# A change to a kernel

A Trainium2 kernel in raw Bass. Each change is traced through the code before it is run; then its result is given, and at the end why.

## The inputs

From the reference program:

~~~python
kernel_name = 'mk_hybrid_d1_jaxref_r4_18c4ee'
~~~

The reference program's inputs, by name, type and shape:

~~~text
L0_attn_a_x: float32 [16, 512, 256]
L0_attn_a_Wq: float32 [256, 256]
L0_attn_a_Wk: float32 [256, 256]
L0_attn_a_Wv: float32 [256, 256]
L0_attn_a_Wo: float32 [256, 256]
L0_attn_b_Wq: float32 [256, 256]
L0_attn_b_bq: float32 [256]
L0_attn_b_Wk: float32 [256, 256]
L0_attn_b_bk: float32 [256]
L0_attn_b_Wv: float32 [256, 256]
L0_attn_b_bv: float32 [256]
L0_attn_b_Wf: float32 [16, 256]
L0_attn_b_bf: float32 [16]
L0_attn_b_Wo: float32 [256, 256]
L0_attn_b_bo: float32 [256]
L0_ffn_router_w: float32 [64, 256]
L0_ffn_w_gate: float32 [64, 256, 192]
L0_ffn_w_up: float32 [64, 256, 192]
L0_ffn_w_down: float32 [64, 192, 256]
L0_ffn_ws_gate_up: float32 [256, 384]
L0_ffn_ws_down: float32 [192, 256]
~~~

## The kernel

This version passes the check below. Parts that the changes do not touch are left out, as marked.

~~~python
import numpy as np
def wait(eng, sem, value):
    if not isinstance(value, int) or value > 0:
        eng.wait_ge(sem, value)
def passed_by(eng, passed):
    eng.sem_inc(passed, 1)
def walk(eng, total, trip, look_back, stages):
    deepest = max(lag for lag, _ in stages)
    lead = trip * -(-(deepest + look_back) // trip)
    def step(s, k, peeled):
        for lag, stage in stages:
            if not peeled or 0 <= s - lag < total:
# ... lines 13 to 22 left out
def attention_project(nc, dram, x_in, wq, wk, wv, const, ahead):
# ... lines 24 to 28 left out
    P, D, H, DK = 128, 256, 16, 16
    TPB, TRIP = 4, 8
    S = TPB * P
    SEQS = 16
    TILES = SEQS * TPB
    HALF = DK // 2
    with ExitStack() as ctx:
        def sb(name, shape, dt=fp32):
            return ctx.enter_context(nc.sbuf_tensor("a1_" + name, shape, dt))
# ... lines 38 to 104 left out
        def _(pool):
# ... lines 106 to 108 left out
            def inverse_deviation(n, k):
# ... lines 110 to 124 left out
            walk(pool, TILES, TRIP, TRIP, [(0, inverse_deviation), (4, rotated), (7, split)])
        @block.vector
        def _(dve):
# ... lines 128 to 147 left out
            def rotate(n, k):
# ... lines 149 to 153 left out
                heads = ps_qk[u][:].rearrange("p (h d) -> p h d", d=DK)
                turned = rot_sin[:, u, :].rearrange("p (h d) -> p h d", d=DK)
                cos_b = cos[:, j, :].rearrange("p (o d) -> p o d", o=1).to_broadcast([P, 2 * H, DK])
                nc.vector.tensor_tensor(rot_cos[:, u, :].rearrange("p (h d) -> p h d", d=DK), heads, cos_b, ALU.mult)
                for part in range(2):
                    dims = slice(part * HALF, (part + 1) * HALF)
                    sin_b = sin[:, j, dims].rearrange("p (o d) -> p o d", o=1).to_broadcast([P, 2 * H, HALF])
                    last = nc.vector.tensor_tensor(turned[:, :, dims], heads[:, :, 1 - part::2], sin_b, ALU.mult)
# ... lines 162 to 231 left out
def attention_mix(nc, dram, x_in, x_out, const):
# ... lines 233 to 237 left out
    P, D, H, DK, S = 128, 256, 16, 16, 512
# ... lines 239 to 245 left out
    HALF = H // 2
    VW = 2 * DK
    L_TURN, L_MSPLIT, L_S, L_PV, L_OCOPY, L_OTURN, L_ONORM = 1, 2, 12, 17, 18, 19, 20
    L_ATT = L_ONORM + 1
    with ExitStack() as ctx:
        def sb(name, shape, dt=fp32):
            return ctx.enter_context(nc.sbuf_tensor("a2_" + name, shape, dt))
# ... lines 253 to 320 left out
        def _(sp):
            def load_qk(b, u, f):
                wait(sp, s_ready, 2 * (H * (b - 2) + HALF * (f + 1)))
                heads = slice(f * HALF, (f + 1) * HALF)
                for tiles, parts_of, half in ((qs, Q_PARTS, 0), (ks, K_PARTS, 2)):
                    for slot, part in enumerate(parts_of):
                        src = dram["parts"][b, 4 * part + half + f].rearrange("(h d) t -> d h t", d=DK)
                        sp.dma_start(tiles[u][slot * DK:(slot + 1) * DK, heads, :], src).then_inc(qk_loaded[u][f], 16)
            def load_m(b, u, f):
                wait(sp, m_low, 2 * b + f + 1)
                wait(sp, m_high, 2 * b + f + 1)
                heads = slice(f * HALF, (f + 1) * HALF)
                for part in range(2):
                    sp.dma_start(qs[u][K_MAX + part:K_MAX + part + 1, heads, :], m_parts[:, f, part, :]).then_inc(m_loaded[f], 16)
# ... lines 335 to 476 left out
        def _(dve):
# ... lines 478 to 495 left out
            def normalise(n, step):
# ... lines 497 to 500 left out
                heads = ps_w[:].rearrange("p t (j w) -> p t j w", w=VW)
                nc.vector.reciprocal(rden[:, group % 2], heads[:, :, :, DK]).then_inc(rden_done, 1)
# ... lines 503 to 505 left out
                over = rden[:, group % 2].rearrange("p t (j o) -> p t j o", o=1).to_broadcast([P, QT, 4, DK])
                nc.vector.tensor_tensor(dst, heads[:, :, :, 0:DK], over, ALU.mult).then_inc(o_normed, 1)
# ... lines 508 to 521 left out
        def _(act):
# ... lines 523 to 529 left out
            def exponentials(n, step):
# ... lines 531 to 533 left out
                for half in range(2):
                    act.wait_ge(s_ready, n.count(2 * PERIOD, 2 * n.k + half + 1))
                    nc.scalar.activation(probs[:, group % 2, n.h % 4, 2 * half:2 * half + 2, :], ps_s[half][:], ACT.Exp,
# ... lines 537 to 553 left out
def moe_route(nc, tag, dram, x_in, const):
# ... lines 555 to 559 left out
    P, D, T, E, B = 128, 256, 8192, 64, 4
# ... lines 561 to 563 left out
    with ExitStack() as ctx:
        def sb(name, shape, dt=fp32):
            return ctx.enter_context(nc.sbuf_tensor(f"{tag}r_" + name, shape, dt))
# ... lines 567 to 628 left out
        def _(pool):
# ... lines 630 to 633 left out
            def inverse_deviation(n, k):
# ... lines 635 to 639 left out
            walk(pool, TILES, B, B, [(0, inverse_deviation)])
# ... lines 641 to 688 left out
        def _(act):
# ... lines 690 to 698 left out
            def exponential(n, k):
                act.wait_ge(logit_done, n + 1)
                wait(act, picked_done, n - B + 1)
                nc.scalar.activation(expd[:, k, :], logit[:, k, :], ACT.Exp).then_inc(exp_done, 1)
# ... lines 703 to 733 left out
def moe_shared(nc, tag, x_out, const):
# ... lines 735 to 739 left out
    P, D, T, E, SF, CAP = 128, 256, 8192, 64, 192, 128
    SR = SF - P
    S = 512
# ... lines 743 to 746 left out
        def sb(name, shape, dt=fp32):
            return ctx.enter_context(nc.sbuf_tensor(f"{tag}s_" + name, shape, dt))
# ... lines 749 to 869 left out
def moe_experts(nc, tag, dram, x_out, w_gate, w_up, w_down, const):
# ... lines 871 to 875 left out
    P, D, T, E, F, B = 128, 256, 8192, 64, 192, 8
# ... lines 877 to 879 left out
        def sb(name, shape, dt=fp32):
            return ctx.enter_context(nc.sbuf_tensor(f"{tag}e_" + name, shape, dt))
# ... lines 882 to 967 left out
            walk(act, E, B, B, [(2, copy_x), (3, silu)])
        @block.vector
        def _(dve):
            def hidden(e, k):
                u = k % 2
                dve.wait_ge(silu_done, e + 1)
                wait(dve, y_ready, e - 1)
                nc.vector.tensor_tensor(hT[0:FR, u, 0, :], act_g[0:FR, u, 0, :], ps_h[u][FR:P, 1, :], ALU.mult)
                nc.vector.tensor_tensor(hT[FR:P, u, 0, :], act_g[FR:P, u, 0, :], ps_h[u][0:FR, 2, :], ALU.mult)
                nc.vector.tensor_tensor(hT[0:FR, u, 1, :], act_g[0:FR, u, 1, :], ps_h[u][FR:P, 2, :], ALU.mult).then_inc(h_done, 1)
            def weigh(e, k):
                u = k % 2
                dve.wait_ge(y_ready, e + 1)
                wait(dve, scattered, 16 * (e - B + 1))
                nc.vector.tensor_scalar(y[:, k, :], ps_y[u][:], xg[:, k, bass.ds(e + D, 1)], None, ALU.mult).then_inc(y_done, 1)
            walk(dve, E, B, B, [(3, hidden), (4, weigh)])
def forget_attention(nc, x_in, x_out, const):
    import concourse.bass as bass
    from concourse import mybir
    from contextlib import ExitStack
    fp32, bf16 = mybir.dt.float32, mybir.dt.bfloat16
    ALU, ACT, AX = mybir.AluOpType, mybir.ActivationFunctionType, mybir.AxisListType
    P, D, H, DK, B = 128, 256, 16, 16, 8
    STEPS, COLS, GROUPS = 16, 8, 64
    SG = 4
    VB = 12
    VW = 2 * DK
    VF = D + H
    ROWS, HALVES, PAIR = 4, 2, 2
    HOLD = 18
    FAR, NO_EXP = -1e30, -1e4
    TERMS = 3
    L_NORM, L_TURN, L_VF, L_LOGS, L_FEED, L_PHI, L_UPTO, L_EXPAND, L_S, L_PV, L_OUT, L_ADD = 1, 2, 3, 4, 6, 7, 8, 10, 11, 12, 13, 14
    def place(h):
        return h % 8 // PAIR * 4 + h // 8 * PAIR + h % PAIR
    with ExitStack() as ctx:
        def sb(name, shape, dt=fp32):
            return ctx.enter_context(nc.sbuf_tensor("b_" + name, shape, dt))
        def pb(name, shape, dt=fp32):
            return ctx.enter_context(nc.psum_tensor("b_" + name, shape, dt))
        def sem(name):
            return nc.alloc_semaphore("b_" + name)
        w_qk = sb("w_qk", [P, 2, 2 * D])
        w_vf = sb("w_vf", [P, 2, VF])
        w_o = sb("w_o", [P, 2, D])
        w_rows, f_rows = const["b_w_rows"], const["b_f_rows"]
        b_qk, b_vf, b_o = const["b_qk"], const["b_vf"], const["b_o"]
        ident = const["ident_sb"]
        later = const["later_sb"]
        upto = const["upto_sb"]
        own = const["own_sb"]
        head_rows = const["head_rows_sb"]
        minus_half = sb("minus_half", [P, 1])
        eps = sb("eps", [P, 1])
        odd_even = sb("odd_even", [P, PAIR])
        minus_b = sb("minus_b", [P, 4])
        plus_one = sb("plus_one", [P, 4])
        far = sb("far", [P, PAIR])
        no_exp = sb("no_exp", [P, PAIR])
        q_plus_one = sb("q_plus_one", [P, HALVES, PAIR])
        first_row = sb("first_row", [P, 1])
        first_rows = sb("first_rows", [P, P], bf16)
        b_rest = sb("b_rest", [P, VF + D])
        b_terms = sb("b_terms", [P, VF + D], bf16)
        den_row = sb("den_row", [P, 1])
        den_eps = sb("den_eps", [P, 1])
        xt = sb("xt", [P, HOLD, D])
        stats = sb("stats", [P, 2, 6])
        mean_var = sb("mean_var", [P, 4, 2])
        var_eps = sb("var_eps", [P, 2, 1])
        rstd = sb("rstd", [P, 4, 1])
        xn = sb("xn", [P, 4, D])
        xnT = sb("xnT", [P, 2, 2, SG * P])
        e_qk = sb("e_qk", [P, 2, PAIR, SG * P])
        r_qk = sb("r_qk", [P, 2, SG * P])
        q_bd = sb("q_bd", [P, 2, HALVES, SG, PAIR, P])
        kT = sb("kT", [P, 2, HALVES, SG * P])
        v_aug = sb("v_aug", [P, VB, H, VW])
        z_f = sb("z_f", [P, 2, SG, H])
        low_f = sb("low_f", [P, 2, SG, H])
        abs_f = sb("abs_f", [P, 2, SG, H])
        log_f = sb("log_f", [P, 2, SG, H])
        log_upto = sb("log_upto", [P, 2, H, STEPS])
        decay = sb("decay", [P, 2, H, STEPS])
        spread = sb("spread", [P, 2, H, STEPS, COLS])
        weight = sb("weight", [P, 2, H, P])
        o_sb = sb("o_sb", [P, 2, 4 * P])
        den = sb("den", [P, 2, H])
        att = sb("att", [P, 2, D])
        attT = sb("attT", [P, 2, 2, P])
        xo = sb("xo", [P, B, D])
        ps_p = pb("ps_p", [P, SG * P])
        ps_a = pb("ps_a", [P, SG * P])
        ps_s = [pb(f"ps_s{u}", [P, HALVES, PAIR * P]) for u in range(ROWS)]
        ps_o = pb("ps_o", [P, 4, P])
        ps_w = pb("ps_w", [P, 4, P])
        setup, masks_done, w_turned, w_copied = (sem(n) for n in ("setup", "masks_done", "w_turned", "w_copied"))
        x_loaded = [sem(f"x_loaded{k}") for k in range(HOLD)]
        stored = [sem(f"stored{k}") for k in range(B)]
        (stats_done, mv_done, ve_done, rstd_done, xn_done, x_turned, xnT_done, vf_ready, v_copied, f_copied, p_ready, r_done, e_done, phi_done,
         low_done, abs_done, f_exp_done, f_log_done, log_done, upto_done, sums_ready, decay_done, spread_done, s_ready, weight_done,
         o_ready, o_copied, o_turned, den_done, att_done, att_turned, attT_done, out_ready, added) = (sem(n) for n in (
             "stats_done", "mv_done", "ve_done", "rstd_done", "xn_done", "x_turned", "xnT_done", "vf_ready", "v_copied", "f_copied",
             "p_ready", "r_done", "e_done", "phi_done", "low_done", "abs_done", "f_exp_done", "f_log_done", "log_done", "upto_done", "sums_ready",
             "decay_done", "spread_done", "s_ready", "weight_done", "o_ready", "o_copied", "o_turned", "den_done", "att_done",
             "att_turned", "attT_done", "out_ready", "added"))
        block = ctx.enter_context(nc.Block())
        def group_rows(t, n):
            return t.rearrange("(s c) d -> s c d", s=STEPS)[:, bass.ds(n * COLS, COLS), :]
        def in_turn(stages):
            for s in range(GROUPS + max(lag for lag, _ in stages)):
                for lag, stage in stages:
                    if 0 <= s - lag < GROUPS:
                        stage(s - lag)
        @block.sync
        def _(sp):
            def load(n):
                wait(sp, added, n - HOLD + 1)
                sp.dma_start(xt[:, n % HOLD, :], group_rows(x_in, n)).then_inc(x_loaded[n % HOLD], 16)
            def store(n):
                sp.wait_ge(added, n + 1)
                sp.dma_start(group_rows(x_out, n), xo[:, n % B, :]).then_inc(stored[n % B], 16)
            in_turn([(0, load), (HOLD - 1, store)])
            for k in range(B):
                sp.wait_ge(stored[k], 16 * GROUPS // B)
        @block.gpsimd
        def _(pool):
            nc.gpsimd.memset(minus_half[:], -0.5).then_inc(setup, 1)
            nc.gpsimd.memset(eps[:], 1e-5).then_inc(setup, 1)
            nc.gpsimd.memset(v_aug[:], 0.0).then_inc(setup, 1)
            pool.wait_ge(setup, 3)
            nc.gpsimd.memset(v_aug[:, :, :, DK:DK + 1], 1.0).then_inc(setup, 1)
            def inverse_deviation(n):
                pool.wait_ge(mv_done, n + 1)
                nc.gpsimd.tensor_tensor(var_eps[:, n % 2], mean_var[:, n % 4, 1:2], eps[:], ALU.add).then_inc(ve_done, 1)
                pool.wait_ge(ve_done, n + 1)
                wait(pool, xn_done, n - 3)
                nc.gpsimd.tensor_tensor(rstd[:, n % 4], var_eps[:, n % 2], minus_half[:], ALU.pow).then_inc(rstd_done, 1)
            def log_gates(n):
                pool.wait_ge(log_done, n // SG + 1)
                wait(pool, sums_ready, n - 1)
                nc.gpsimd.tensor_tensor(log_upto[:, n % 2], log_f[:, n // SG % 2, n % SG, :].rearrange("p (h o) -> p h o", o=1).to_broadcast([P, H, STEPS]),
                                        upto[:].rearrange("p (o t) -> p o t", o=1).to_broadcast([P, H, STEPS]), ALU.mult).then_inc(upto_done, 1)
            def expand(r):
                def stage(n):
                    if r == 0:
                        pool.wait_ge(decay_done, n + 1)
                    wait(pool, weight_done, ROWS * (n - 2) + r + 1)
                    heads = slice(4 * r, 4 * r + 4)
                    nc.gpsimd.tensor_tensor(spread[:, n % 2, heads].rearrange("p h t c -> p (h t) c"),
# ... lines 1118 to 1125 stand in the diff
            nc.vector.tensor_reduce(den_row[:], ident[:, DK:P:VW], AX.X, ALU.add).then_inc(masks_done, 1)
            nc.vector.tensor_reduce(first_row[:], ident[:, 0:32 * TERMS:32], AX.X, ALU.add).then_inc(masks_done, 1)
            nc.vector.tensor_scalar(minus_b[:], b_qk[:], -1.0, None, ALU.mult).then_inc(masks_done, 1)
            nc.vector.tensor_scalar(plus_one[:], b_qk[:], 1.0, None, ALU.add).then_inc(masks_done, 1)
            nc.vector.tensor_copy(b_rest[:, 0:D], b_vf[:, 0:D]).then_inc(masks_done, 1)
            nc.vector.tensor_copy(b_rest[:, D:VF].rearrange("p (r h j) -> p r h j", r=ROWS, h=HALVES),
                                  b_vf[:, D:VF].rearrange("p (h r j) -> p r h j", r=ROWS, h=HALVES)).then_inc(masks_done, 1)
            nc.vector.tensor_copy(b_rest[:, VF:], b_o[:]).then_inc(masks_done, 1)
            dve.wait_ge(masks_done, 8)
            nc.vector.tensor_scalar(den_eps[:], den_row[:], 1e-6, None, ALU.mult).then_inc(masks_done, 1)
            nc.vector.tensor_scalar(no_exp[:], odd_even[:], -NO_EXP, NO_EXP, ALU.mult, ALU.add).then_inc(masks_done, 1)
            nc.vector.tensor_scalar(far[:], odd_even[:], -FAR, FAR, ALU.mult, ALU.add).then_inc(masks_done, 1)
            nc.vector.tensor_copy(first_rows[:], first_row[:].to_broadcast([P, P])).then_inc(masks_done, 1)
            nc.vector.tensor_copy(b_terms[:], b_rest[:]).then_inc(masks_done, 1)
            dve.wait_ge(masks_done, 13)
            for half in range(HALVES):
                nc.vector.tensor_scalar(q_plus_one[:, half, :], far[:], plus_one[:, half:half + 1], None, ALU.add).then_inc(masks_done, 1)
            for i in range(TERMS - 1):
                rows = slice(0, 32 * (TERMS - 1 - i))
                dve.wait_ge(masks_done, 13 + (0 if i == 0 else HALVES + 2 * i))
                nc.vector.tensor_tensor(b_rest[rows, :], b_rest[rows, :], b_terms[rows, :], ALU.subtract).then_inc(masks_done, 1)
                dve.wait_ge(masks_done, 13 + HALVES + 2 * i + 1)
                nc.vector.tensor_copy(b_terms[rows, :], b_rest[rows, :]).then_inc(masks_done, 1)
            for i in range(5):
                dve.wait_ge(w_turned, i + 1)
                bank = (ps_o, ps_w)[i % 2]
                if i < 4:
                    dst = (w_qk[:, :, 0:D], w_qk[:, :, D:2 * D], w_vf[:, :, 0:D], w_o[:])[i]
                    nc.vector.tensor_copy(dst, bank[:].rearrange("p (c r) a -> p c (r a)", c=2)).then_inc(w_copied, 1)
                else:
                    for half in range(HALVES):
                        dst = w_vf[:, :, D:VF].rearrange("p c (r h j) -> p c r h j", r=ROWS, h=HALVES)[:, :, :, half, :]
                        last = nc.vector.tensor_copy(dst, bank[:, 0:2, half * 8:half * 8 + 8].rearrange("p c (r j) -> p c r j", j=PAIR))
                    last.then_inc(w_copied, 1)
            def statistics(n):
                dve.wait_ge(x_loaded[n % HOLD], 16 * (n // HOLD + 1))
                nc.vector.bn_stats(stats[:, n % 2, :], xt[:, n % HOLD, :]).then_inc(stats_done, 1)
            def aggregate(n):
                dve.wait_ge(stats_done, n + 1)
                wait(dve, xn_done, n - 3)
                nc.vector.bn_aggr(mean_var[:, n % 4, :], stats[:, n % 2, :]).then_inc(mv_done, 1)
            def normalise(n):
                dve.wait_ge(rstd_done, n + 1)
                wait(dve, x_turned, n - 3)
                nc.vector.tensor_scalar(xn[:, n % 4, :], xt[:, n % HOLD, :], mean_var[:, n % 4, 0:1], rstd[:, n % 4],
                                        ALU.subtract, ALU.mult).then_inc(xn_done, 1)
            def negative_gates(n):
                if n % SG == SG - 1:
                    u = n // SG % 2
                    dve.wait_ge(f_copied, n + 1)
                    nc.vector.tensor_scalar(low_f[:, u], z_f[:, u], 0.0, None, ALU.min).then_inc(low_done, 1)
                    dve.wait_ge(low_done, n // SG + 1)
                    nc.vector.scalar_tensor_tensor(abs_f[:, u], low_f[:, u], 2.0, z_f[:, u], ALU.mult, ALU.subtract).then_inc(abs_done, 1)
            def gate_logs(n):
                if n % SG == SG - 1:
                    u = n // SG % 2
                    dve.wait_ge(f_log_done, n // SG + 1)
                    wait(dve, upto_done, SG * (n // SG - 1))
                    nc.vector.tensor_tensor(log_f[:, u], low_f[:, u], abs_f[:, u], ALU.subtract).then_inc(log_done, 1)
            def features(n):
                sg, blk = n // SG, n % SG
                half = blk % HALVES
                dve.wait_ge(e_done, n + 1)
                wait(dve, s_ready, SG * (sg - 1))
                if blk < HALVES:
                    for j in range(PAIR):
                        last = nc.vector.scalar_tensor_tensor(q_bd[:, sg % 2, half, :, j, :], ps_p[:].rearrange("p (g t) -> p g t", t=P),
                                                              q_plus_one[:, half, j:j + 1], e_qk[:, n % 2, j, :].rearrange("p (g t) -> p g t", t=P),
                                                              ALU.add, ALU.max)
                else:
                    last = nc.vector.scalar_tensor_tensor(kT[:, sg % 2, half, :], ps_p[:], plus_one[:, blk:blk + 1], e_qk[:, n % 2, 0, :], ALU.add, ALU.max)
                last.then_inc(phi_done, 1)
            def weigh(r):
                def stage(n):
                    if r == 0:
                        dve.wait_ge(s_ready, n + 1)
                        wait(dve, o_ready, n - 1)
                    dve.wait_ge(spread_done, ROWS * n + r + 1)
                    heads = slice(4 * r, 4 * r + 4)
                    nc.vector.tensor_tensor(weight[:, n % 2, heads, :], ps_s[r][:].rearrange("p h (j t) -> p (h j) t", t=P),
                                            spread[:, n % 2, heads].rearrange("p h t c -> p h (t c)"), ALU.mult).then_inc(weight_done, 1)
                return stage
            def invert(n):
                dve.wait_ge(o_turned, n + 1)
                nc.vector.reciprocal(den[:, n % 2, :], ps_w[:].rearrange("p i (j w) -> p (i j) w", w=VW)[:, :, DK]).then_inc(den_done, 1)
            def divide(n):
                dve.wait_ge(den_done, n + 1)
                wait(dve, att_turned, n - 1)
                nc.vector.tensor_tensor(att[:, n % 2, :].rearrange("p (h d) -> p h d", d=DK), ps_w[:].rearrange("p i (j w) -> p (i j) w", w=VW)[:, :, 0:DK],
                                        den[:, n % 2, :].rearrange("p (h o) -> p h o", o=1).to_broadcast([P, H, DK]), ALU.mult).then_inc(att_done, 1)
            def add(n):
                dve.wait_ge(out_ready, n + 1)
                wait(dve, stored[n % B], 16 * (n // B))
                nc.vector.tensor_tensor(xo[:, n % B, :], ps_w[:].rearrange("p i a -> p (i a)")[:, D:2 * D], xt[:, n % HOLD, :], ALU.add).then_inc(added, 1)
            in_turn([(L_ADD, add), (0, statistics), (0, aggregate), (L_PHI, features), (L_S, weigh(0)), (L_S, weigh(1)), (L_S, weigh(2)),
                     (L_OUT, invert), (L_OUT, divide), (L_S, weigh(3)), (L_NORM, normalise), (L_VF, negative_gates), (L_LOGS, gate_logs)])
        @block.scalar
        def _(act):
            act.preload_act_table_set("natural_log_exp_and_others")
            act.wait_ge(masks_done, 13 + HALVES + 2 * (TERMS - 1))
            act.wait_ge(setup, 4)
            def evacuate_x(n):
                sg = n // SG
                act.wait_ge(x_turned, n + 1)
                wait(act, p_ready, SG * (sg - 1))
                nc.scalar.activation(xnT[:, sg % 2, :, n % SG * P:(n % SG + 1) * P], ps_a[:, 0:D].rearrange("p (c t) -> p c t", c=2), ACT.Copy).then_inc(xnT_done, 1)
            def evacuate_values(n):
                act.wait_ge(vf_ready, n + 1)
                wait(act, o_ready, n - VB + 1)
                nc.scalar.activation(v_aug[:, n % VB, :, 0:DK], ps_a[:, 0:D].rearrange("p (h d) -> p h d", d=DK), ACT.Copy).then_inc(v_copied, 1)
                wait(act, log_done, n // SG - 1)
                nc.scalar.activation(z_f[:, n // SG % 2, n % SG, :], ps_a[:, D:VF], ACT.Copy).then_inc(f_copied, 1)
            def exponentials(n):
                blk = n % SG
                act.wait_ge(p_ready, n + 1)
                nc.scalar.activation(r_qk[:, n % 2, :], ps_p[:], ACT.Relu, bias=minus_b[:, blk:blk + 1], scale=-1.0).then_inc(r_done, 1)
                act.wait_ge(r_done, n + 1)
                wait(act, phi_done, n - 1)
                if blk < HALVES:
                    for j in range(PAIR):
                        last = nc.scalar.activation(e_qk[:, n % 2, j, :], r_qk[:, n % 2, :], ACT.Exp, bias=no_exp[:, j:j + 1], scale=-1.0)
                else:
                    last = nc.scalar.activation(e_qk[:, n % 2, 0, :], r_qk[:, n % 2, :], ACT.Exp, scale=-1.0)
                last.then_inc(e_done, 1)
            def gate_exponentials(n):
                if n % SG == SG - 1:
                    u = n // SG % 2
                    act.wait_ge(abs_done, n // SG + 1)
                    nc.scalar.activation(abs_f[:, u], abs_f[:, u], ACT.Exp).then_inc(f_exp_done, 1)
                    act.wait_ge(f_exp_done, n // SG + 1)
                    nc.scalar.activation(abs_f[:, u], abs_f[:, u], ACT.Ln, bias=1.0).then_inc(f_log_done, 1)
            def decays(n):
                act.wait_ge(sums_ready, n + 1)
                wait(act, spread_done, n - 1)
                nc.scalar.activation(decay[:, n % 2].rearrange("p h t -> p (h t)"), ps_a[:, 0:D], ACT.Exp).then_inc(decay_done, 1)
            def copy_output(n):
                act.wait_ge(o_ready, n + 1)
                wait(act, o_turned, n - 1)
                nc.scalar.activation(o_sb[:, n % 2, :], ps_o[:].rearrange("p i a -> p (i a)"), ACT.Identity, bias=den_eps[:]).then_inc(o_copied, 1)
            def copy_att(n):
                act.wait_ge(att_turned, n + 1)
                wait(act, out_ready, n - 1)
                nc.scalar.activation(attT[:, n % 2], ps_w[:, 0:2, :], ACT.Copy).then_inc(attT_done, 1)
            in_turn([(L_VF, evacuate_values), (L_PV, copy_output), (L_TURN, evacuate_x), (L_LOGS, gate_exponentials), (L_OUT, copy_att),
                     (L_FEED, exponentials), (L_UPTO, decays)])
        @block.tensor
        def _(pe):
            for i in range(5):
                wait(pe, w_copied, i - 1)
                bank = (ps_o, ps_w)[i % 2]
                for c in range(2):
                    if i < 4:
                        for r in range(2):
                            last = nc.tensor.transpose(bank[:, 2 * c + r, :], w_rows[:, 2 * i + r, c * P:(c + 1) * P], ident[:])
                    else:
                        last = nc.tensor.transpose(bank[:, c, 0:H], f_rows[:, c * P:(c + 1) * P], ident[0:H, 0:H])
                last.then_inc(w_turned, 1)
            pe.wait_ge(w_copied, 5)
            pe.wait_ge(masks_done, 13 + HALVES + 2 * (TERMS - 1))
            def project_values(n):
                sg, at = n // SG, n % SG * P
                pe.wait_ge(xnT_done, min(n + L_VF - L_TURN, GROUPS))
                wait(pe, decay_done, n + L_VF - L_UPTO)
                nc.tensor.matmul(ps_a[:, 0:VF], first_rows[:], b_terms[:, 0:VF], start=True, stop=False)
                for c in range(2):
                    last = nc.tensor.matmul(ps_a[:, 0:VF], xnT[:, sg % 2, c, at:at + P], w_vf[:, c, :], start=False, stop=c == 1)
                last.then_inc(vf_ready, 1)
            def turn_x(n):
                pe.wait_ge(xn_done, n + 1)
                wait(pe, f_copied, n + L_TURN - L_VF + 1)
                wait(pe, xnT_done, n)
                wait(pe, decay_done, n + L_TURN - L_UPTO)
                for c in range(2):
                    last = nc.tensor.transpose(ps_a[:, c * P:(c + 1) * P], xn[:, n % 4, c * P:(c + 1) * P], ident[:])
                last.then_inc(x_turned, 1)
            def sum_logs(n):
                pe.wait_ge(upto_done, n + 1)
                pe.wait_ge(xnT_done, min(n + L_UPTO - L_TURN + 1, GROUPS))
                pe.wait_ge(f_copied, min(n + L_UPTO - L_VF + 1, GROUPS))
                wait(pe, decay_done, n)
                nc.tensor.matmul(ps_a[:, 0:D], later[:], log_upto[:, n % 2].rearrange("p h t -> p (h t)"), start=True, stop=True).then_inc(sums_ready, 1)
            def project_features(n):
                sg, blk = n // SG, n % SG
                pe.wait_ge(xnT_done, SG * (sg + 1))
                wait(pe, phi_done, n)
                for c in range(2):
                    last = nc.tensor.matmul(ps_p[:], w_qk[:, c, blk * P:(blk + 1) * P], xnT[:, sg % 2, c, :], start=c == 0, stop=c == 1)
                last.then_inc(p_ready, 1)
            def scores(n):
                sg, g = n // SG, n % SG
                pe.wait_ge(phi_done, SG * (sg + 1))
                wait(pe, weight_done, ROWS * n)
                for half in range(HALVES):
                    for r in range(ROWS):
                        rows = slice(32 * r, 32 * r + 32)
                        last = nc.tensor.matmul(ps_s[r][:, half, :], kT[rows, sg % 2, half, g * P:(g + 1) * P],
                                                q_bd[rows, sg % 2, half, g, :, :].rearrange("p j t -> p (j t)"), start=True, stop=True)
                last.then_inc(s_ready, 1)
            def mix_values(n):
                pe.wait_ge(weight_done, ROWS * (n + 1))
                wait(pe, o_copied, n)
                for i in range(4):
                    for j in range(4):
                        h = 4 * i + j
                        last = nc.tensor.matmul(ps_o[VW * j:VW * (j + 1), i, :], v_aug[:, n % VB, h, :], weight[:, n % 2, place(h), :], start=True, stop=True)
                last.then_inc(o_ready, 1)
            def turn_output(n):
                pe.wait_ge(o_copied, n + 1)
                wait(pe, added, n)
                for i in range(4):
                    last = nc.tensor.transpose(ps_w[:, i, :], o_sb[:, n % 2, i * P:(i + 1) * P], ident[:])
                last.then_inc(o_turned, 1)
            def turn_att(n):
                pe.wait_ge(att_done, n + 1)
                for c in range(2):
                    last = nc.tensor.transpose(ps_w[:, c, :], att[:, n % 2, c * P:(c + 1) * P], ident[:])
                last.then_inc(att_turned, 1)
            def project_out(n):
# ... lines 1344 to 1349 left out
            in_turn([(L_S, scores), (L_VF, project_values), (L_PV, mix_values), (L_TURN, turn_x), (L_OUT, turn_output), (L_FEED, project_features),
                     (L_OUT, turn_att), (L_UPTO, sum_logs), (L_OUT, project_out)])
def held_constants(nc, ctx, a):
    from concourse import mybir
    fp32 = mybir.dt.float32
    P, D, E, SF, STEPS = 128, 256, 64, 192, 16
# ... lines 1356 to 1376 left out
    ahead.append((hold("b_f_rows", [STEPS, D])[:], a["L0_attn_b_Wf"]))
# ... lines 1378 to 1381 left out
    for name, parts in (("b_vf", "vf"), ("b_o", "o")):
        tile, at = hold(name, [P, sum(a["L0_attn_b_b" + m].shape[0] for m in parts)]), 0
        for m in parts:
            bias = a["L0_attn_b_b" + m]
            n = bias.shape[0]
            ahead.append((tile[:, at:at + n], bias.rearrange("(o n) -> o n", o=1).to_broadcast([P, n])))
# ... lines 1388 to 1391 left out
def program(nc, a):
# ... lines 1393 to 1395 left out
    P, D, T, E, SEQS, S = 128, 256, 8192, 64, 16, 512
# ... lines 1397 to 1429 left out
def constants():
    P, S, DK, T = 128, 512, 16, 8192
# ... lines 1432 to 1466 left out
~~~

## The check

Each version is built for the chip and then run in the instruction-level simulator with its race detector on. The run must end, and the outputs must be finite and agree with the reference within bounds. A version can fail by a data race, a semaphore race, a deadlock, NaN or inf, wrong values, a read of memory that it has not written, or a refusal by the build. The simulator fills memory that was never written with NaN and refuses most reads of bytes that still belong to an earlier tile.

## Change 1, to the kernel above

~~~diff
--- before.py
+++ after.py
@@ -1118,8 +1118,8 @@
                                             decay[:, n % 2, heads].rearrange("p h (t o) -> p (h t) o", o=1).to_broadcast([P, 4 * STEPS, COLS]),
                                             own[:].rearrange("p (o t) -> p o t", o=1).to_broadcast([P, 4, P]), ALU.mult).then_inc(spread_done, 1)
                 return stage
-            in_turn([(0, inverse_deviation), (L_EXPAND, expand(0)), (L_EXPAND, expand(1)), (L_EXPAND, expand(2)), (L_EXPAND, expand(3)),
-                     (L_UPTO, log_gates)])
+            in_turn([(0, inverse_deviation), (L_UPTO, log_gates), (L_EXPAND, expand(0)), (L_EXPAND, expand(1)), (L_EXPAND, expand(2)),
+                     (L_EXPAND, expand(3))])
         @block.vector
         def _(dve):
             nc.vector.tensor_reduce(odd_even[:], head_rows[:].rearrange("p (i j) -> p j i", j=PAIR), AX.X, ALU.add).then_inc(masks_done, 1)
~~~

### Trace

1. The diff has one hunk: the `in_turn` list of the pool block.
   - `(L_UPTO, log_gates)` moves from last to directly after `inverse_deviation`, ahead of the four `expand` entries.
   - Pool-side buffers: `log_upto` (written), `log_f` (read), `decay` (read), `spread` (written).
   - Semaphores: `upto_done`, `spread_done`, with waits on `log_done`, `sums_ready`, `decay_done`, `weight_done`.
   - No shape, operand, index or wait value changes.

2. The pool order, with L_UPTO = 8 and L_EXPAND = 10.
   - At step s the old order was `inverse_deviation(s)`, `expand(0..3)(s-10)`, `log_gates(s-8)`. With n = s-8 this puts `expand(n-2)` before `log_gates(n)`.
   - The new order puts `log_gates(n)` before `expand(n-2)`.
   - First trips: at s=8, `log_gates(0)`. At s=9, `log_gates(1)`. At s=10, `log_gates(2)`, then `expand(0..3)(0)`. At s=71, the last `log_gates(63)`, then `expand(61)`. At s=72 and 73, only `expand(62)` and `expand(63)`.

3. Can the earlier `log_gates` deadlock?
   - It waits `log_done, n // SG + 1` and `sums_ready, n - 1`.
   - For n=2 the second is 1, from `sum_logs(0)`, which needs `upto_done` 1, `xnT_done` 7, `f_copied` 6 and no decay. None of these needs `expand(0)`.
   - For n=20, `sums_ready` 19 comes from `sum_logs(18)` at PE step 26. PE has by then passed `scores(15)`, needing weights through group 14, so `expand(14)` from pool step 24. The pool is at step 28.
   - `log_done` 6 comes from `gate_logs(23)` at DVE step 27, after `weigh(16)`, which needs `expand(16)` from pool step 26.
   - Everything needed lies earlier in the pool queue, so no cycle appears.

4. Are `log_upto` and `log_f` still protected?
   - `log_gates(n)` overwrites slot n%2, last read by `sum_logs(n-2)`. `wait(pool, sums_ready, n - 1)` covers that read.
   - `gate_logs` overwrites `log_f` two supergroups on, under `wait(dve, upto_done, SG * (n // SG - 1))`. At n=11 that is 4, which covers `log_gates(0..3)`. Both close on their own waits, independent of the move.

5. Is `decay` still protected against its next writer?
   - `decays(n)` writes `decay[:, n % 2]`, whose previous contents are read by `expand(0..3)(n-2)`.
   - Its waits are `act.wait_ge(sums_ready, n + 1)` and `wait(act, spread_done, n - 1)`.
   - Each `expand(r)` stage ends `.then_inc(spread_done, 1)`, so a group adds four; `weigh` agrees with `ROWS * n + r + 1`. Completing `expand(n-2)` means `spread_done` = 4(n-1), while the wait asks for n-1.
   - For n=2 the wait is 1, needing only `expand(0)(0)`; stages 1 to 3 may still read slot 0. For n=20 it asks 19, met inside group 4, while the readers are in group 18, up to 76.

6. What ordered them before?
   - `decays(n)` needs `sum_logs(n)`, which does `pe.wait_ge(upto_done, n + 1)`, raised by `log_gates(n)`. Formerly `log_gates(n)` followed `expand(n-2)` on the pool queue, which the Trainium skill's PSUM page calls strict FIFO.
   - After the move, the same chain reaches back only to `expand(n-3)`, which reads the other slot.

7. Does another chain order `expand(n-2)` before `decays(n)`?
   - PE before `sum_logs(n)` at step n+8: `scores(n-3)` waits `weight_done` 4(n-3), covering groups through n-4. `mix_values(n-4)` covers the same. `turn_x(n+6)` waits `normalise(n+6)`, at DVE step n+7, after `weigh(n-4)`.
   - `project_features(n+2)` waits `features(n+1)`, which at DVE step n+8 stands before `weigh(n-3)`.
   - ACT before `decays(n)` in that step: `copy_output(n-4)`, `copy_att(n-5)`, `gate_exponentials(n+4)`, `evacuate_x(n+6)`, `exponentials(n+2)`. None needs group n-2.
   - For n=2, `sum_logs(2)` can run once `log_gates(2)` is done, while the pool still runs the four `expand` operations of group 0. After stage 0 completes, nothing stops `decays(2)` writing all of `decay[:, 0]`, including heads 4..15 that stages 1 to 3 read. The suspicion stands.

8. Remaining place: `spread`. `expand(r)(n)` keeps `wait(pool, weight_done, ROWS * (n - 2) + r + 1)`, which covers the read by `weigh(r)(n-2)`. That closes.

9. Forecast: the unordered write-after-read on `decay`, between `decays(n)` and `expand(1..3)(n-2)` from n=2 on, is the only fault found. The race detector should report it before any wrong value is compared; deadlock is excluded by step 3. The version should fail by a data race.

Verdict before the run: it fails with a data race (chance of passing: 4 in 100).

### Result

The version failed with a data race.

~~~text
RaceCondition: Single-core race (core 0)
WRITE(b_decay) without proper synchronization with prior op READ(b_decay) which is Pool instruction #783, but this WRITE is only synchronized with Pool instructions through #782.
Prior Instruction I-10320 :  PL TensorTensor out=[dt.float32@b_spread_set+512:[[4096, 128], [1, 512]]] in=[dt.float32@b_decay_set+64:[[512, 128], [1, 64], [0, 8]], dt.float32@held_own_sb_set:[[128, 128], [0, 4], [1, 128]]] op=AluOpType.mult  update:S[b_spread_done]++1
Current Instruction I-13426 : ACT Activation wait:S[b_spread_done]>=1 out=[dt.float32@b_decay_set:[[512, 128], [1, 256]]] in=[dt.float32@b_ps_a_set:[[512, 128], [1, 256]], 0, 1, 0] func=ActivationFunctionType.Exp  update:S[b_decay_done]++1
~~~

## Trying a fix

Steps 5 to 7 found it: I-13426 is `decays(2)`, released by `b_spread_done` >= 1. I-10320, reading `b_decay_set+64`, is `expand(1)(0)`, Pool #783. The wait counts groups; `spread_done` counts stages. It must ask for `ROWS * (n - 1)`, at the writer, keeping the new order.

~~~diff
--- before.py
+++ after.py
@@ -1257,5 +1257,5 @@
             def decays(n):
                 act.wait_ge(sums_ready, n + 1)
-                wait(act, spread_done, n - 1)
+                wait(act, spread_done, ROWS * (n - 1))
                 nc.scalar.activation(decay[:, n % 2].rearrange("p h t -> p (h t)"), ps_a[:, 0:D], ACT.Exp).then_inc(decay_done, 1)
             def copy_output(n):
~~~

For n=2 the wait asks 4, all stages of `expand(0..3)(0)`; in general it covers every reader in group n-2. The risk is a deadlock. `expand(n-2)` needs `decays(n-2)` and `weigh(r)(n-4)`, both from earlier steps, and the old pool order already put it before `decays(n)`, so no new cycle forms. Further increments come later on the same pool queue. No other buffer seems to have leaned on the old order. Chance of passing: 95 in 100.

The patched version passed the check.

The run confirms that `ROWS * (n - 1)` orders `decays(n)` behind all of group n-2 with no deadlock, in the simulator and not on a chip. The patch cures the fault and keeps the moved `log_gates`. It gives up the unsafe overlap of `decays(n)` with `expand(n-2)`, which the old queue order also excluded. A PE wait before `sum_logs(n)` could close it too, but would hold the later PE work.

## Why change 1 failed

A compute write into a reused slot must be ordered after the completion of every earlier reader on another engine, by its own wait or by another chain; where a wait does it, the value must be counted in the semaphore's own unit. The rule comes from the message and the code's counts. Before the change, the pool order and the `upto_done` chain hid the weak wait. A chip can be harmed (not run): the Trainium skill's architecture page says engines synchronize only through semaphores, so stages 1 to 3 could read group 2's decays for group 0.

The trace in hindsight. Steps 5 to 7 decided it: the count of four per group against n-1, the lost `upto_done` chain, and the search for a substitute.

Step 7's list of ACT work omits `evacuate_values(n+5)`. Its `o_ready` wait is n-6 and its `log_done` waits concern earlier gates, so the finding holds. The step also omits `turn_att(n-5)` on PE, which waits for `divide(n-5)`; that stands on the DVE after `weigh(0..2)(n-3)` and so reaches `expand(2)(n-3)`, still not group n-2.

Step 9 names too few readers. Stages 1 to 3 are the unordered ones only for n=2. From n=3 on the wait of n-1 is below 4(n-2)+1, the count that `expand(0)(n-2)` raises, so all four stages of group n-2 are unordered against `decays(n)`.

Step 6 rests on queue order alone, while the skill's GPSIMD page warns that Pool order is no barrier between cores. The old chain still held, because `upto_done` rises only after all eight cores finish, each in order.

The patched version keeps the moved order and ran to the end, agreeing with step 3 on deadlock.

To carry over. When a stage is moved within one engine's queue, find which buffer reuses were ordered only through that stage's semaphore, and recount the explicit waits left on them. A wait of n-1 on a semaphore raised four times per group does not cover the readers in group n-2, which need 4(n-1).
